# A change to a kernel

A Trainium2 kernel in raw Bass. Each change is traced through the code before it is run; then its result is given, and at the end why.

## The inputs

The reference program's inputs, by name, type and shape:

~~~text
x: float32 [2, 2048, 512]
ctx_1024: float32 [2, 128, 512]
mask_Bx1x1xS2_ik0: int32 [2, 1, 1, 128]
mask_1x1xSxS2_ik0: int32 [1, 1, 2048, 128]
g_xattn: float32 [1]
g_ffn: float32 [1]
L0_xattn_Wq: float32 [512, 512]
L0_xattn_bq: float32 [512]
L0_xattn_Wk: float32 [512, 512]
L0_xattn_bk: float32 [512]
L0_xattn_Wv: float32 [512, 512]
L0_xattn_bv: float32 [512]
L0_ffn_router: float32 [512, 8]
L0_ffn_experts_gate: float32 [8, 512, 256]
L0_ffn_experts_up: float32 [8, 512, 256]
L0_ffn_experts_down: float32 [8, 256, 512]
L0_ffn_shared_gate: float32 [512, 512]
L0_ffn_shared_up: float32 [512, 512]
L0_ffn_shared_down: float32 [512, 512]
~~~

## The kernel

This version passes the check below. Parts that the changes do not touch are left out, as marked.

~~~python
from contextlib import ExitStack
import concourse.bass as bass
import numpy as np
from concourse import mybir
F32, F16 = mybir.dt.float32, mybir.dt.float16
I32, U32 = mybir.dt.int32, mybir.dt.uint32
# ... lines 7 to 13 stand in the diff
H, D = 16, 32
NX, DX, DS, TOP = 8, 256, 512, 2
TOK = B * S
NT = TOK // P
EC = E // P
HG = H // EC
REGION = TOK
# ... lines 21 to 28 left out
TINY = 2.0 ** -100
EXPONENT = 0x7F800000
def build(nc, x, ctx_t, pad, sub, gates, wq_t, wk_t, wv_t, bq, bk, bv, router, w_gu, w_down, s_gu, s_down, out):
# ... lines 32 to 40 left out
    with ExitStack() as ctx:
        def sb(name, shape, dt=F32):
            return ctx.enter_context(nc.sbuf_tensor(name, shape, dt))
        def sems(names):
            return [ctx.enter_context(nc.semaphore(n)) for n in names.split()]
        bank = [ctx.enter_context(nc.psum_tensor(f"bank{i}", [P, 512], F32)) for i in range(8)]
        CH = 2048
        EXPERT_CHUNKS, SHARED_CHUNKS = NX * EC * 2 * DX // CH, EC * 2 * DS // CH
        CHUNKS = EXPERT_CHUNKS + SHARED_CHUNKS
        XD = DX // P * E
        DOWN_CHUNKS = NX * XD // CH
        ALL_CHUNKS = CHUNKS + DOWN_CHUNKS
        weights = sb("weights", [P, ALL_CHUNKS * CH])
        gu = weights[:, :].bitcast(F16)
        DOWN_AT = CHUNKS * 2 * CH
        def raw(i):
            return weights[:, bass.ds((i + 1) * CH, CH)]
        def halves(i):
            return [gu[:, bass.ds((2 * i + k) * CH, CH)] for k in range(2)]
# ... lines 60 to 65 left out
        ident = sb("ident", [P, P])
        ident16 = sb("ident16", [P, P], F16)
        before = sb("before", [P, P], F16)
        ones = sb("ones", [P, P], F16)
        pad_raw = sb("pad_raw", [P, B, T], I32)
        pad_bias = sb("pad_bias", [P, B, T])
        pad_keep = sb("pad_keep", [P, B, T])
        gate_raw = sb("gate_raw", [P, 2])
        gate = sb("gate", [P, 2])
        bq_s = sb("bq_s", [P, EC])
        bk_s = sb("bk_s", [P, EC])
# ... lines 77 to 84 stand in the diff
        region_at = sb("region_at", [P, NX])
        token_no = sb("token_no", [P, HALF, B], I32)
        step_at = sb("step_at", [P, NT])
        upto_e = sb("upto_e", [P, NX, NX])
        slot_no = sb("slot_no", [P, SLOTS])
        zeros_i = sb("zeros_i", [P, LISTS // P], I32)
        seen = sb("seen", [P, NX], F16)
        prob_all = sb("prob_all", [P, NT * TOP])
        row_list = sb("row_list", [P, NT * TOP])
        row_all = sb("row_all", [P, NT * TOP], U32)
        slot_row = sb("slot_row", [P, SLOTS], I32)
        slot_expert = sb("slot_expert", [P, SLOTS], I32)
        ARENA = 21 * 1024
        arena = sb("arena", [P, ARENA])
# ... lines 99 to 112 left out
        last_raw = arena[:, top[0] - 4 * E:top[0]]
# ... lines 114 to 182 left out
        f_h_lo = [carve(DS // 2).bitcast(F16) for _ in range(2)]
        f_top = carve(1)
        f_size = [carve(1) for _ in range(4)]
        f_scale = [carve(1) for _ in range(2)]
        f_back = [carve(1) for _ in range(4)]
        f_ht = carve(DS).bitcast(F16)
        f_c0, f_c1, f_c2 = carve(E), carve(E), carve(E)
# ... lines 190 to 196 stand in the diff
        id_here, xg_here = (sems(f"{n}0 {n}1 {n}2 {n}3") for n in ("id_here", "xg_here"))
# ... lines 198 to 205 stand in the diff
        s_done, max_done, shift_done, exp_done, pt_done, pt_ready, av_done, neg_done = sems(
            "s_done max_done shift_done exp_done pt_done pt_ready av_done neg_done")
        inv_done, attn_done = sems("inv_done0 inv_done1"), sems("attn_done0 attn_done1")
        x1_ready, ln2_stats, ln2_mv, ln2_eps, ln2_std, xn2_ready = sems(
            "x1_ready ln2_stats ln2_mv ln2_eps ln2_std xn2_ready")
        x2t_done, x2t_hi_ready, x2t_ready, logits_done, logit_max, logit_shift, r_exp_done, r_inv_done, r_top_done = sems(
            "x2t_done x2t_hi_ready x2t_ready logits_done logit_max logit_shift r_exp_done r_inv_done r_top_done")
        r_idx_done, first_done, chosen_done, rank_done, at_row_done, row_f_done, row_ready, tok_ready, seen_done, seen_zero = sems(
            "r_idx_done first_done chosen_done rank_done at_row_done row_f_done row_ready tok_ready seen_done seen_zero")
        pass1_over, counts_done, scale_step, plan_step, plan_ready = sems(
            "pass1_over counts_done scale_step plan_step plan_ready")
        gt_done, g_hi_ready, g_lo_ready, gu_done, g_act_ready, g_h_ready, g_top_done, g_size_done, g_scale_done, g_h_hi_done, g_h_lo_done, g_ht_done, g_ht_ready, gd_done, g_y_ready = sems(
            "gt_done g_hi_ready g_lo_ready gu_done g_act_ready g_h_ready g_top_done g_size_done g_scale_done g_h_hi_done g_h_lo_done g_ht_done g_ht_ready gd_done g_y_ready")
        f_idx_ready, fu_done, f_act_ready, f_h_ready, f_top_done, f_size_done, f_scale_done, f_h_hi_done, f_h_lo_done, f_ht_done, f_ht_ready, fd_done, f_c0_done, f_c1_done, f_c2_done, f_out_ready = sems(
# ... lines 220 to 232 left out
        def pipeline(eng, body, total, lag, span=2, beside=None, inside=None, head=0, start=0):
            head = max(head, lag + 2 + span - 1) // span
            def written_out(its):
                for it in its:
                    body(it // span, it % span)
                    if beside is not None:
                        beside(it)
            written_out(range(start, head * span))
            with eng.Fori(head, total // span) as J:
                for v in range(span):
                    body(J, v)
                    if inside is not None:
                        inside(J, v)
            written_out(range(total // span * span, total + lag))
# ... lines 247 to 249 left out
        LAG1, LAG2, LAG3, SPAN2 = 8, 4, 4, 4
        SPLIT_STEP = 1
        HEAD1 = 12
        peak_order = [i for pair in zip(range(CHUNKS), range(CHUNKS, ALL_CHUNKS)) for i in pair] + list(range(DOWN_CHUNKS, CHUNKS))
        PEAK_AT, peak_counts = 2, [2, 2, 2, 2, 2, 1, 1, 1, 1]
        def found_at(it):
# ... lines 256 to 261 stand in the diff
        def down_raw(i):
            return raw(i) if i < ALL_CHUNKS - 1 else last_raw
        w_gu_flat = w_gu.rearrange("p x c n -> p (x c n)")
        s_gu_flat = s_gu.rearrange("p c n -> p (c n)")
        w_down_flat = w_down.rearrange("p x c n -> p (x c n)")
        def chunk_src(i):
            if i >= CHUNKS:
                return w_down_flat[:, (i - CHUNKS) * CH:(i - CHUNKS + 1) * CH]
            n = EXPERT_CHUNKS
            return w_gu_flat[:, i * CH:(i + 1) * CH] if i < n else s_gu_flat[:, (i - n) * CH:(i - n + 1) * CH]
        assert NT // 2 - SPLIT_J == CHUNKS
        block = ctx.enter_context(nc.Block())
        @block.sync
        def _(sp):
            sp.dma_start(ctx_s, ctx_t).then_inc(kv_in, 16)
            sp.dma_start(wk_s, wk_t).then_inc(kv_in, 16)
            for dst, src in ((gate_raw[:, :], gates), (bq_s[:, :], bq), (bk_s[:, :], bk), (bv_s, bv),
                             (router_s[:, :, :], router), (pad_raw[:, :, :], pad)):
                sp.dma_start(dst, src).then_inc(small_in, 16)
            sp.dma_start(wq_raw, wq_t.rearrange("p c n -> p (c n)")).then_inc(wq_in, 16)
            sp.dma_start(wv_s, wv_t).then_inc(v_in, 16)
            def body(J, v):
                n, j, u = tile(J, v, 6)
                if live(n, NT):
                    sp.wait_ge(x1_ready, n + 1)
                    sp.dma_start(x1_dram[bass.ds(j * P + u * S, P), :], x1[u]).then_inc(x1_out[u], 16)
                n, j, u = tile(J, v, 7)
                if live(n, NT):
                    sp.wait_ge(xn2_ready, n + 1)
                    sp.dma_start(xn_dram[bass.ds(j * P + u * S, P), :], xn2[u]).then_inc(xn2_out[u], 16)
                    sp.wait_ge(x2t_ready, n + 1)
                    sp.dma_start(xt_dram[bass.ds(n, 1)].rearrange("a p d -> (a p) d"), x2t[u]).then_inc(x2t_out[u], 16)
                n, j, u = tile(J, v, 0)
                if live(n, NT):
                    need(sp, xn_ready, n - 1)
                    sp.dma_start(x_in[u], x_tiles[bass.ds(j + u * HALF, 1)].rearrange("a p d -> (a p) d")).then_inc(x_here[u], 16)
                    if u == 0:
                        need(sp, sub_set, j)
                        sp.dma_start(sub_raw, sub_tiles[bass.ds(j, 1)].rearrange("a p d -> (a p) d")).then_inc(sub_here, 16)
                n, j, u = tile(J, v, 4)
                if live(n, NT):
                    need(sp, x1_ready, n - 1)
                    sp.dma_start(x_res[u], x_tiles[bass.ds(j + u * HALF, 1)].rearrange("a p d -> (a p) d")).then_inc(res_here[u], 16)
# ... lines 305 to 311 stand in the diff
                sp.wait_ge(xn2_out[u], 16 * HALF)
                sp.wait_ge(x2t_out[u], 16 * HALF)
                sp.wait_ge(rows_out[u], 16 * TOP * HALF)
            sp.wait_ge(plan_ready, 1)
            sp.drain().then_inc(pass1_over, 1)
            sp.wait_ge(pass1_over, 5)
            def body2(J, v):
                s, j, u = tile(J, v, 0, 4, SPAN2)
                if live(s, SLOTS):
                    need(sp, xg_here[u], 16 * j)
                    r = sp.value_load(slot_row[0:1, bass.ds(s, 1)], min_val=0, max_val=LISTS - P)
                    sp.dma_start(id_in[u], list_dram[bass.ds(r, P), :]).then_inc(id_here[u], 16)
            def body3(J, v):
                n, j, u = tile(J, v, 0)
                if live(n, NT):
                    need(sp, fu_done, n - 1)
                    sp.dma_start(f_x[u], xt_dram[bass.ds(n, 1)].rearrange("a p d -> (a p) d")).then_inc(f_x_here[u], 16)
                n, j, u = tile(J, v, 2)
                if live(n, NT):
                    need(sp, f_out_ready, n - 1)
                    sp.dma_start(f_x1[u], x1_dram[bass.ds(j * P + u * S, P), :]).then_inc(f_x1_here[u], 16)
            def beside2(it):
                if it == 3:
                    sp.wait_ge(prep_lo, 1 + ALL_CHUNKS)
                    sp.dma_start(swd_raw, s_down.rearrange("p c n -> p (c n)")).then_inc(swd_in, 16)
                if it >= SLOTS:
                    body3((it - SLOTS) // 2, (it - SLOTS) % 2)
            pipeline(sp, body2, SLOTS, LAG2, SPAN2, beside=beside2)
            pipeline(sp, body3, NT, LAG3, start=LAG2)
        @block.gpsimd
        def _(pool):
            g = nc.gpsimd
            g.memset(ident[:, :], 0.0).then_inc(pool_set, 1)
            g.memset(ones[:, :], 1.0).then_inc(pool_set, 1)
# ... lines 346 to 352 stand in the diff
            g.affine_select(out=before[:, :], in_=ones[:, :], compare_op=ALU.is_gt, fill=0.0, base=0,
                            pattern=[[1, P]], channel_multiplier=-1).then_inc(const_set, 1)
            g.iota(expert_no[:, :], [[1, NX]], base=0, channel_multiplier=0, allow_small_or_imprecise_dtypes=True).then_inc(const_set, 1)
            g.iota(region_at[:, :], [[REGION, NX]], base=0, channel_multiplier=0, allow_small_or_imprecise_dtypes=True).then_inc(const_set, 1)
            g.iota(token_no[:, :, :], [[P, HALF], [S, B]], base=0, channel_multiplier=1).then_inc(const_set, 1)
            g.iota(step_at[:, :], [[P, NT]], base=0, channel_multiplier=0, allow_small_or_imprecise_dtypes=True).then_inc(const_set, 1)
            g.iota(slot_no[:, :], [[1, SLOTS]], base=0, channel_multiplier=0, allow_small_or_imprecise_dtypes=True).then_inc(const_set, 1)
            g.iota(upto_e[:, :, :], [[1, NX], [-1, NX]], base=0, channel_multiplier=0, allow_small_or_imprecise_dtypes=True).then_inc(const_set, 1)
            pool.wait_ge(small_in, 96)
            pool.wait_ge(const_set, 8)
            g.tensor_scalar(upto_e[:, :, :], upto_e[:, :, :], 0.0, None, ALU.is_ge).then_inc(const_set, 1)
# ... lines 364 to 371 stand in the diff
                def shift(k):
                    n, j, u = tile(J, v, 3)
                    if live(n, NT):
                        pool.wait_ge(max_done, group(n, k))
                        sc = score[u].rearrange("p (h t) -> p h t", h=H)[:, k * HG:(k + 1) * HG, :]
                        mx = peaks_of[u][:, k * HG:(k + 1) * HG].unsqueeze(2).to_broadcast([P, HG, T])
# ... lines 378 to 380 left out
                if live(n, NT):
                    if u == 0:
                        hold(pool, pool_passed, (sub_here, 16 * (j + 1)))
                        g.tensor_scalar(sub_bias, sub_raw, 0.0, MASKED, ALU.is_equal, ALU.mult).then_inc(sub_set, 1)
                    pool.wait_ge(sub_set, j + 1)
                    need(pool, max_done, group(n - 2, EC - 1))
                    g.tensor_tensor(mask_bias[u], sub_bias, pad_keep[:, u, :], ALU.mult).then_inc(mask_half, 1)
# ... lines 388 to 399 left out
                if live(n, NT):
# ... lines 401 to 405 left out
                    g.tensor_scalar(norm[u][:, 2:3], mv[u][:, 0:1], norm[u][:, 1:2], -1.0, ALU.mult, ALU.mult).then_inc(ln1_norm, 1)
                n, j, u = tile(J, v, 8)
                if live(n, NT):
                    need(pool, rows_out[u], 16 * TOP * j)
                    g.tensor_copy(tok_i[u], token_no[:, :, :].rearrange("p j b -> p (j b)")[:, bass.ds(n, 1)]).then_inc(tok_ready, 1)
                    hold(pool, pool_passed, (tok_ready, n + 1), (row_ready, n + 1))
# ... lines 412 to 422 stand in the diff
                s, j, u = tile(J, v, 0, 4, SPAN2)
                if live(s, SLOTS):
                    hold(pool, pool_passed, (gt_done, s - 3), (id_here[u], 16 * (j + 1)))
                    g.indirect_dma_start(xg[u], None, xn_dram, bass.IndirectOffsetOnAxis(ap=id_in[u], axis=0)).then_inc(xg_here[u], 16)
            def body3(J, v):
                n, j, u = tile(J, v, 1)
                if live(n, NT):
                    need(pool, f_y_here[u], 16 * TOP * j)
                    for k in range(TOP):
                        g.tensor_copy(f_idx[u][k], row_all[:, bass.ds(n * TOP + k, 1)]).then_inc(f_idx_ready, 1)
                    hold(pool, pool_passed, (f_idx_ready, n * TOP + TOP), (f_c2_done, n - 1))
# ... lines 434 to 442 stand in the diff
                if it >= SLOTS:
                    body3((it - SLOTS) // 2, (it - SLOTS) % 2)
            pipeline(pool, body2, SLOTS, LAG2, SPAN2, beside=beside2)
            pipeline(pool, body3, NT, LAG3, start=LAG2)
        @block.scalar
        def _(act):
            a = nc.scalar
            act.wait_ge(small_in, 96)
# ... lines 451 to 459 stand in the diff
                if live(n, NT):
                    act.wait_ge(xt_done, n + 1)
                    need(act, q_done, n)
                    a.activation(x_hi, bank[0][:, :], ACT.Copy, scale=X_SCALE).then_inc(hi_ready, 1)
                def take_probs(k):
                    n, j, u = tile(J, v, 4)
# ... lines 466 to 479 left out
                if live(n, NT):
                    act.wait_ge(logit_shift, n + 1)
                    need(act, r_idx_done, n)
                    a.activation(r_exp, bank[1][:, 0:NX], ACT.Exp, scale=w_back[:, 4:5], bias=logit_neg, accum_out=r_sum).then_inc(r_exp_done, 1)
# ... lines 484 to 506 left out
                if live(n, NT):
                    act.wait_ge(q_done, n + 1)
                    need(act, s_done, group(n - 2, EC - 1))
                    for c in range(EC):
                        last = a.activation(q_t[u][:, c * P:(c + 1) * P], bank[0][:, c * P:(c + 1) * P], ACT.Identity,
                                            scale=w_back[:, 0:1], bias=bq_s[:, c:c + 1])
                    last.then_inc(q_ready, 1)
            def beside(it):
                for i in found_at(it + 2):
                    if i >= CHUNKS:
                        act.dma_start(weights[:, i * CH:(i + 1) * CH], chunk_src(i)).then_inc(chunk_in[i], 16)
                        continue
                    if i == CHUNKS - 1:
                        act.wait_ge(peak_step, 2 * DOWN_CHUNKS)
# ... lines 521 to 534 stand in the diff
                    return
                i = J - SPLIT_J
                act.wait_ge(prep_lo, i + 1)
                a.activation(halves(i)[0], raw(i), ACT.Copy, scale=w_scale[:, 1:2]).then_inc(prep_hi, 1)
            pipeline(act, body, NT, LAG1, beside=beside, inside=inside, head=HEAD1)
            down_high(ALL_CHUNKS - 1)
            a.drain().then_inc(pass1_over, 1)
            act.wait_ge(pass1_over, 5)
            def body2(J, v):
# ... lines 544 to 549 left out
                if live(s, SLOTS):
                    act.wait_ge(g_y_ready, s + 1)
                    act.dma_start(y_dram[bass.ds(s * P, P), :], g_y[u]).then_inc(y_out[u], 16)
# ... lines 553 to 563 left out
                if live(s, SLOTS):
                    act.wait_ge(gu_done, s + 1)
                    need(act, g_h_ready, s - 1)
                    a.activation(g_act[u], bank[2 + u][:, 0:DX], ACT.Silu, scale=w_back[:, 1:2]).then_inc(g_act_ready, 1)
            def body3(J, v):
# ... lines 569 to 574 left out
                if live(n, NT):
                    act.wait_ge(f_out_ready, n + 1)
                    act.dma_start(out_tiles[bass.ds(j + u * HALF, 1)].rearrange("a p d -> (a p) d"), f_out[u]).then_inc(f_out_done[u], 16)
                n, j, u = tile(J, v, 2)
                if live(n, NT):
                    act.wait_ge(f_scale_done, n + 1)
                    need(act, f_ht_done, n - 1)
                    a.activation(f_h_hi[u], f_h[u], ACT.Copy, scale=f_scale[u]).then_inc(f_h_hi_done, 1)
                n, j, u = tile(J, v, 1)
                if live(n, NT):
                    act.wait_ge(fu_done, n + 1)
                    need(act, f_h_ready, n - 1)
# ... lines 587 to 593 stand in the diff
            pipeline(act, body2, SLOTS, LAG2, SPAN2, beside=beside2)
            pipeline(act, body3, NT, LAG3, start=LAG2)
            for u in range(2):
                act.wait_ge(f_out_done[u], 16 * HALF)
        @block.vector
# ... lines 599 to 626 stand in the diff
            d.scalar_tensor_tensor(wq[:, 1, :], wq_raw, w_scale[:, 0:1], wq[:, 0, :], ALU.mult, ALU.subtract).then_inc(prep_lo, 1)
            def keys_and_values():
                dve.wait_ge(small_in, 96)
                dve.wait_ge(kv_set, 1)
                for c in range(EC):
                    dve.wait_ge(kv_mm, 1)
                    for h in range(HG):
                        rows = slice(h * D, (h + 1) * D)
                        d.tensor_scalar(kbd[rows, :, c, h * T:(h + 1) * T], bank[c][rows, 0:B * T].rearrange("p (b t) -> p b t", b=B),
                                        bk_s[rows, c:c + 1], float(D) ** -0.5, ALU.add, ALU.mult)
                dve.wait_ge(kv_mm, 2)
# ... lines 638 to 640 left out
                last.then_inc(kv_set, 1)
            dve.wait_ge(gate_set, 2)
            dve.wait_ge(const_set, 11)
            dve.wait_ge(seen_zero, 1)
            def body(J, v):
# ... lines 646 to 655 left out
                def normalise(half, lag):
                    n, j, u = tile(J, v, lag)
                    if live(n, NT):
# ... lines 659 to 663 left out
                        d.tensor_tensor(attn[:, half * hs * D:(half + 1) * hs * D].rearrange("p (h d) -> p h d", h=hs), av[:, :, 0:D],
                                        inv.unsqueeze(2).to_broadcast([P, hs, D]), ALU.mult).then_inc(attn_done[half], 1)
# ... lines 666 to 670 left out
                if live(n, NT):
# ... lines 672 to 674 left out
                    d.tensor_scalar(xn2[u], x1[u], mv2[u][:, 0:1], norm2[u][:, 1:2], ALU.subtract, ALU.mult).then_inc(xn2_ready, 1)
                n, j, u = tile(J, v, 2)
                if live(n, NT):
                    dve.wait_ge(hi_ready, n + 1)
                    d.scalar_tensor_tensor(x_lo, bank[0][:, :], X_SCALE, x_hi, ALU.mult, ALU.subtract).then_inc(lo_ready, 1)
# ... lines 680 to 686 left out
                if live(n7, NT):
                    dve.wait_ge(logits_done, n7 + 1)
                    d.tensor_reduce(logit_top, bank[1][:, 0:NX], AX.X, ALU.max, negate=True).then_inc(logit_max, 1)
                    dve.wait_ge(logit_max, n7 + 1)
                    d.tensor_scalar(logit_neg, logit_top, w_back[:, 4:5], None, ALU.mult).then_inc(logit_shift, 1)
                maxima(1)
                normalise(1, 5)
                if live(n5, NT):
# ... lines 695 to 698 left out
                    d.scalar_tensor_tensor(x1[u5], attn, gate[:, 0:1], x_res[u5], ALU.mult, ALU.add).then_inc(x1_ready, 1)
# ... lines 700 to 709 left out
                if live(n, NT):
                    dve.wait_ge(max_done, group(n, EC - 1))
                    need(dve, exp_done, group(n - 1, EC - 1))
                    d.tensor_scalar(peaks_neg, peaks_of[u][:, H - HG:H], -1.0, None, ALU.mult).then_inc(neg_done, 1)
# ... lines 714 to 719 left out
                if live(n8, NT):
                    dve.wait_ge(at_row_done, n8 + 1)
                    d.tensor_tensor_reduce(junk[0], at_row, first[u8], 1.0, 0.0, ALU.mult, ALU.add, row_f[:, 0:1])
                    d.tensor_tensor_reduce(junk[1], at_row, second[u8], 1.0, 0.0, ALU.mult, ALU.add, row_f[:, 1:2]).then_inc(row_f_done, 1)
                if live(n7, NT):
# ... lines 725 to 728 left out
                    d.tensor_scalar(prob_all[:, bass.ds(n7 * TOP, TOP)], r_top[:, 0:TOP], r_inv, None, ALU.mult)
# ... lines 730 to 732 left out
                if live(n, NT):
                    dve.wait_ge(x2t_hi_ready, n + 1)
                    d.scalar_tensor_tensor(x2t[u][:, E:2 * E], bank[1][:, :], X_SCALE, x2t[u][:, 0:E], ALU.mult, ALU.subtract).then_inc(x2t_ready, 1)
# ... lines 736 to 738 left out
                if live(n8, NT):
# ... lines 740 to 742 left out
                    d.tensor_copy(row_list[:, bass.ds(n8 * TOP, TOP)], row_f)
# ... lines 744 to 747 left out
            def beside(it):
                def largest(i, w):
                    dve.wait_ge(chunk_in[i], 16)
                    d.tensor_reduce(peak[:, 1 + i:2 + i], w, AX.X, ALU.max, apply_absolute_value=True).then_inc(peak_step, 1)
                if it == 1:
                    keys_and_values()
                for i in found_at(it):
                    largest(i, raw(i) if i < CHUNKS else weights[:, i * CH:(i + 1) * CH])
                if it == PEAK_AT + len(peak_counts) - 1:
# ... lines 757 to 765 stand in the diff
                hi, lo = down_halves(i)
                dve.wait_ge(prep_hi, i + 2)
                d.scalar_tensor_tensor(lo, by_expert(down_raw(i)), w_scale[:, 2:3], hi, ALU.mult, ALU.subtract).then_inc(prep_lo, 1)
            def inside(J, v):
                if v != 1:
                    return
                i = J - SPLIT_J
                hi, lo = halves(i)
                dve.wait_ge(prep_hi, i + 2)
                d.scalar_tensor_tensor(lo, raw(i), w_scale[:, 1:2], hi, ALU.mult, ALU.subtract).then_inc(prep_lo, 1)
            pipeline(dve, body, NT, LAG1, beside=beside, inside=inside, head=HEAD1)
# ... lines 777 to 787 left out
            link(d.tensor_reduce(n_tiles, r3, AX.X, ALU.add))
            d.tensor_scalar(ahead, n_tiles, -float(P), float(REGION), ALU.mult, ALU.add)
            link(d.tensor_tensor(le, upto_e[:, :, :], n_tiles.unsqueeze(1).to_broadcast([P, NX, NX]), ALU.mult))
            link(d.tensor_reduce(upto, le, AX.X, ALU.add))
# ... lines 792 to 795 left out
            link(d.tensor_tensor(pn, p3, ahead.unsqueeze(1).to_broadcast([P, SLOTS, NX]), ALU.mult))
            link(d.tensor_reduce(row_sf, pn, AX.X, ALU.add))
            link(d.scalar_tensor_tensor(row_sf, slot_no[:, :], float(P), row_sf, ALU.mult, ALU.add))
            d.tensor_copy(slot_row[:, :], row_sf).then_inc(plan_ready, 1)
            link(d.tensor_reduce(expert_f, p3, AX.X, ALU.add))
# ... lines 801 to 805 left out
            link(d.tensor_tensor(l3, l3, ahead[:, 0:NX - 1].unsqueeze(1).to_broadcast([P, NT * TOP, NX - 1]), ALU.mult))
            link(d.tensor_reduce(row_slots, l3, AX.X, ALU.add))
            link(d.tensor_tensor(row_slots, row_list[:, :], row_slots, ALU.subtract))
            link(d.tensor_copy(row_all[:, :], row_slots))
            down_low(ALL_CHUNKS - 1)
            dve.wait_ge(pass1_over, 5)
            def body2(J, v):
                s, j, u = tile(J, v, 2, 2, SPAN2)
                if live(s, SLOTS):
                    dve.wait_ge(g_h_hi_done, s + 1)
                    need(dve, g_ht_done, s - 1)
                    d.scalar_tensor_tensor(g_h_lo[u], g_h[u], g_scale[u], g_h_hi[u], ALU.mult, ALU.subtract).then_inc(g_h_lo_done, 1)
                s, j, u = tile(J, v, 0, 2, SPAN2)
                if live(s, SLOTS):
                    dve.wait_ge(g_hi_ready, s + 1)
                    need(dve, gu_done, s - 1)
                    d.scalar_tensor_tensor(g_lo[u], bank[u][:, :], X_SCALE, g_hi[u], ALU.mult, ALU.subtract).then_inc(g_lo_ready, 1)
                s, j, u = tile(J, v, 3, 2, SPAN2)
                size = g_size[(v - 3) % 4]
                if live(s, SLOTS):
                    dve.wait_ge(gd_done, s + 1)
                    need(dve, y_out[u], 16 * j)
                    d.tensor_scalar(g_y[u], bank[6 + u][:, :], size, w_back[:, 2:3], ALU.mult, ALU.mult).then_inc(g_y_ready, 1)
                s, j, u = tile(J, v, 1, 2, SPAN2)
                size = g_size[(v - 1) % 4]
                if live(s, SLOTS):
                    dve.wait_ge(g_act_ready, s + 1)
                    need(dve, g_h_lo_done, s - 1)
                    d.scalar_tensor_tensor(g_h[u], bank[2 + u][:, DX:2 * DX], w_back[:, 1:2], g_act[u], ALU.mult, ALU.mult).then_inc(g_h_ready, 1)
                    dve.wait_ge(g_h_ready, s + 1)
                    d.tensor_reduce(g_top, g_h[u], AX.X, ALU.max, apply_absolute_value=True).then_inc(g_top_done, 1)
                    dve.wait_ge(g_top_done, s + 1)
                    d.tensor_scalar(size, g_top, TINY, 1.0 / H_TOP, ALU.max, ALU.mult).then_inc(g_size_done, 1)
                    dve.wait_ge(g_size_done, s + 1)
                    d.reciprocal(g_scale[u], size).then_inc(g_scale_done, 1)
            def body3(J, v):
                n, j, u = tile(J, v, 2)
                if live(n, NT):
                    dve.wait_ge(f_h_hi_done, n + 1)
                    need(dve, f_ht_done, n - 1)
                    d.scalar_tensor_tensor(f_h_lo[u], f_h[u], f_scale[u], f_h_hi[u], ALU.mult, ALU.subtract).then_inc(f_h_lo_done, 1)
                n, j, u = tile(J, v, 3)
                if live(n, NT):
                    dve.wait_ge(f_y_here[u], 16 * TOP * (j + 1))
                    d.tensor_scalar(f_c0, f_y[u][0], prob_all[:, bass.ds(n * TOP, 1)], None, ALU.mult).then_inc(f_c0_done, 1)
                    dve.wait_ge(fd_done, n + 1)
                    dve.wait_ge(f_c0_done, n + 1)
                    d.scalar_tensor_tensor(f_c1, bank[7][:, :], f_back[u], f_c0, ALU.mult, ALU.add).then_inc(f_c1_done, 1)
                    dve.wait_ge(f_c1_done, n + 1)
                    d.scalar_tensor_tensor(f_c2, f_y[u][1], prob_all[:, bass.ds(n * TOP + 1, 1)], f_c1, ALU.mult, ALU.add).then_inc(f_c2_done, 1)
# ... lines 856 to 858 left out
                    d.scalar_tensor_tensor(f_out[u], f_c2, gate[:, 1:2], f_x1[u], ALU.mult, ALU.add).then_inc(f_out_ready, 1)
                n, j, u = tile(J, v, 1)
                if live(n, NT):
                    dve.wait_ge(f_act_ready, n + 1)
                    need(dve, f_h_lo_done, n - 1)
                    d.scalar_tensor_tensor(f_h[u], bank[4 + u][:, :], w_back[:, 1:2], f_act[u], ALU.mult, ALU.mult).then_inc(f_h_ready, 1)
                    dve.wait_ge(f_h_ready, n + 1)
                    d.tensor_reduce(f_top, f_h[u], AX.X, ALU.max, apply_absolute_value=True).then_inc(f_top_done, 1)
                    dve.wait_ge(f_top_done, n + 1)
                    d.tensor_scalar(f_size[u], f_top, TINY, 1.0 / H_TOP, ALU.max, ALU.mult).then_inc(f_size_done, 1)
                    dve.wait_ge(f_size_done, n + 1)
                    d.tensor_scalar(f_back[u], f_size[u], w_back[:, 3:4], None, ALU.mult)
                    d.reciprocal(f_scale[u], f_size[u]).then_inc(f_scale_done, 1)
            def beside2(it):
                if it == 1:
# ... lines 874 to 880 stand in the diff
                if it >= SLOTS:
                    body3((it - SLOTS) // 2, (it - SLOTS) % 2)
            pipeline(dve, body2, SLOTS, LAG2, SPAN2, beside=beside2)
            pipeline(dve, body3, NT, LAG3, start=LAG2)
        @block.tensor
        def _(pe):
            t = nc.tensor
            def transposes(dst, src, count):
                for c in range(count):
                    last = t.transpose(dst[:, c * P:(c + 1) * P], src[:, c * P:(c + 1) * P],
                                       (ident16 if src.dtype == F16 else ident)[:, :])
                return last
            def split_product(dst, hi, lo, w_hi, w_lo, chunks=EC):
                for c in range(chunks):
                    rows = slice(c * P, (c + 1) * P)
                    t.matmul(dst, hi[:, rows], w_hi(c), start=(c == 0), stop=False)
# ... lines 897 to 902 stand in the diff
                    last = t.matmul(bank[co][:, 0:B * T], wk_s[:, ci, co * P:(co + 1) * P], ctx_s[:, ci, :],
                                    start=(ci == 0), stop=(ci == EC - 1))
            last.then_inc(kv_mm, 1)
            pe.wait_ge(v_in, 16)
            for b in range(B):
                for ci in range(EC):
                    last = t.matmul(bank[4 + b][:, :], ctx_s[:, ci, b * T:(b + 1) * T], wv_s[:, ci, :],
                                    start=(ci == 0), stop=(ci == EC - 1))
            last.then_inc(kv_mm, 1)
            pe.wait_ge(const_set, 11)
            pe.wait_ge(kv_set, 2)
            pe.wait_ge(prep_lo, 1)
            pe.wait_ge(router_lo, 1)
            def body(J, v):
                n, j, u = tile(J, v, 2)
                if live(n, NT):
                    pe.wait_ge(xn_ready, n + 1)
                    need(pe, q_ready, n)
                    transposes(bank[0], xn[u], EC).then_inc(xt_done, 1)
                def scores(k):
                    n, j, u = tile(J, v, 3)
                    if live(n, NT):
                        pe.wait_ge(q_ready, n + 1)
# ... lines 926 to 934 left out
                def mix_values(k):
                    n, j, u = tile(J, v, 4)
                    if live(n, NT):
# ... lines 938 to 940 left out
                        for h in range(HG):
                            at = (k % 2 * HG + h) * (D + 1)
                            last = t.matmul(bank[6 + half][:, at:at + D + 1], probs_t[k % 2][:, h * P:(h + 1) * P],
                                            vaug[:, u, k * HG + h, :], start=True, stop=True)
                        last.then_inc(av_done, 1)
                def queries(chunks):
                    n, j, u = tile(J, v, 2)
                    if live(n, NT):
                        pe.wait_ge(lo_ready, n + 1)
                        for co in chunks:
                            dst = bank[0][:, co * P:(co + 1) * P]
                            for ci in range(EC):
                                at = ci * E + co * P
                                xs = slice(ci * P, (ci + 1) * P)
                                t.matmul(dst, wq[:, 0, at:at + P], x_hi[:, xs], start=(ci == 0), stop=False)
                                t.matmul(dst, wq[:, 0, at:at + P], x_lo[:, xs], start=False, stop=False)
                                last = t.matmul(dst, wq[:, 1, at:at + P], x_hi[:, xs], start=False, stop=(ci == EC - 1))
# ... lines 958 to 984 left out
                    pe.wait_ge(chosen_done, n + 1)
                    need(pe, seen_done, n)
                    ranks = bank[1][:, RANK_AT:RANK_AT + NX]
                    t.matmul(ranks, before[:, :], chosen[u], start=True, stop=False)
                    t.matmul(ranks, ones[:, :], seen[:, :], start=False, stop=True).then_inc(rank_done, 1)
                if live(n6, NT):
# ... lines 991 to 997 stand in the diff
            t.drain().then_inc(pass1_over, 1)
            pe.wait_ge(pass1_over, 5)
            pe.wait_ge(prep_lo, 1 + CHUNKS)
            pe.wait_ge(plan_ready, 2)
            def body2(J, v):
                s, j, u = tile(J, v, 3, 2, SPAN2)
# ... lines 1004 to 1015 left out
                if live(s, SLOTS):
                    e = pe.value_load(slot_expert[0:1, bass.ds(s, 1)], min_val=0, max_val=NX - 1)
# ... lines 1018 to 1020 left out
                    split_product(bank[2 + u][:, :], g_hi[u], g_lo[u],
                                  lambda c: gu[:, bass.ds(e * (2 * CH) + c * w, w)],
                                  lambda c: gu[:, bass.ds(e * (2 * CH) + (CH + c * w), w)]).then_inc(gu_done, 1)
                s, j, u = tile(J, v, 3, 2, SPAN2)
                if live(s, SLOTS):
                    e = pe.value_load(slot_expert[0:1, bass.ds(s, 1)], min_val=0, max_val=NX - 1)
                    pe.wait_ge(g_ht_ready, s + 1)
                    need(pe, g_y_ready, s - 1)
                    if isinstance(s, int) and s == 0:
                        pe.wait_ge(prep_lo, 1 + ALL_CHUNKS)
                    split_product(bank[6 + u][:, :], g_ht[:, 0:DX], g_ht[:, DX:2 * DX],
                                  lambda c: gu[:, bass.ds(e * (2 * XD) + (DOWN_AT + c * E), E)],
                                  lambda c: gu[:, bass.ds(e * (2 * XD) + (DOWN_AT + XD + c * E), E)], DX // P).then_inc(gd_done, 1)
            def shared(c, part, half):
                at = (2 * c + part) * DS
                return gu[:, bass.ds((2 * (EXPERT_CHUNKS + at // CH) + half) * CH + at % CH, DS)]
            def body3(J, v):
# ... lines 1038 to 1049 left out
                        last = split_product(bank[2 + 2 * part + u][:, :], f_x[u][:, 0:E], f_x[u][:, E:2 * E],
                                             lambda c: shared(c, part, 0), lambda c: shared(c, part, 1))
                    last.then_inc(fu_done, 1)
                n, j, u = tile(J, v, 3)
                if live(n, NT):
                    pe.wait_ge(f_ht_ready, n + 1)
                    need(pe, f_c1_done, n)
# ... lines 1057 to 1062 stand in the diff
                    pe.wait_ge(g_ht_ready, SLOTS)
                if it == SLOTS + 3:
                    pe.wait_ge(g_y_ready, SLOTS)
                    pe.wait_ge(prep_lo, 2 + ALL_CHUNKS)
                if it >= SLOTS:
                    body3((it - SLOTS) // 2, (it - SLOTS) % 2)
            pipeline(pe, body2, SLOTS, LAG2, SPAN2, beside=beside2)
            pipeline(pe, body3, NT, LAG3, start=LAG2)
# ... lines 1071 to 1106 left out
~~~

## The check

Each version is built for the chip and then run in the instruction-level simulator with its race detector on. The run must end, and the outputs must be finite and agree with the reference within bounds. A version can fail by a data race, a semaphore race, a deadlock, NaN or inf, wrong values, a read of memory that it has not written, or a refusal by the build. The simulator fills memory that was never written with NaN and refuses most reads of bytes that still belong to an earlier tile.

## Change 1, to the kernel above

~~~diff
--- before.py
+++ after.py
@@ -7,7 +7,6 @@
 ALU = mybir.AluOpType
 ACT = mybir.ActivationFunctionType
 AX = mybir.AxisListType
-RMAX = bass.bass_isa.ReduceOp.max
 P = 128
 B, S, E = 2, 2048, 512
 T = 128
@@ -77,8 +76,10 @@
         router_s = sb("router_s", [P, EC, NX])
         router_w = sb("router_w", [P, 2, EC, NX], F16)
         half_power = sb("half_power", [P, 1])
-        peak = sb("peak", [P, 20])
-        peak_all = sb("peak_all", [P, 5])
+        peak = sb("peak", [P, P])
+        peak_top = sb("peak_top", [P, 1])
+        peak_diag = sb("peak_diag", [P, P])
+        ones_f = sb("ones_f", [P, P])
         w_scale = sb("w_scale", [P, 5])
         w_back = sb("w_back", [P, 5])
         expert_no = sb("expert_no", [P, NX])
@@ -190,7 +191,6 @@
         f_out = [carve(E) for _ in range(2)]
         small_in, kv_in, v_in, wq_in, swd_in = sems("small_in kv_in v_in wq_in swd_in")
         chunk_in = sems(" ".join(f"chunk_in{i}" for i in range(ALL_CHUNKS)))
-        again_in = sems(" ".join(f"again_in{i}" for i in range(DOWN_CHUNKS)))
         x_here, res_here, xn2_out, x2t_out, x1_out, rows_out = (
             sems(f"{n}0 {n}1") for n in ("x_here", "res_here", "xn2_out", "x2t_out", "x1_out", "rows_out"))
         sub_here, list_zero = sems("sub_here list_zero")
@@ -198,8 +198,8 @@
         y_out = sems("y_out0 y_out1")
         f_x_here, f_x1_here, f_y_here, f_out_done = (sems(f"{n}0 {n}1") for n in ("f_x_here", "f_x1_here", "f_y_here", "f_out_done"))
         dve_passed, pool_passed, peak_step = sems("dve_passed pool_passed peak_step")
-        const_set, pool_set, peak_set, scale_set, prep_hi, prep_lo, kv_mm, kv_set, gate_set, router_hi, router_lo = sems(
-            "const_set pool_set peak_set scale_set prep_hi prep_lo kv_mm kv_set gate_set router_hi router_lo")
+        const_set, pool_set, peak_set, peak_moved, diag_ready, scale_set, prep_hi, prep_lo, kv_mm, kv_set, gate_set, router_hi, router_lo = sems(
+            "const_set pool_set peak_set peak_moved diag_ready scale_set prep_hi prep_lo kv_mm kv_set gate_set router_hi router_lo")
         ln1_stats, ln1_mv, ln1_eps, ln1_std, ln1_norm, xn_ready = sems("ln1_stats ln1_mv ln1_eps ln1_std ln1_norm xn_ready")
         xt_done, hi_ready, lo_ready, q_done, q_ready = sems("xt_done hi_ready lo_ready q_done q_ready")
         sub_set, mask_half, mask_set = sems("sub_set mask_half mask_set")
@@ -256,6 +256,7 @@
             k = it - PEAK_AT
             return peak_order[sum(peak_counts[:max(k, 0)]):sum(peak_counts[:max(k + 1, 0)])]
         SPLIT_J = HEAD1 // 2
+        SPREAD_IT = HEAD1 - 1
         def split_beside(it):
             k = it - NT
             return range(CHUNKS + k * SPLIT_STEP, CHUNKS + min((k + 1) * SPLIT_STEP, DOWN_CHUNKS - 1)) if k >= 0 else []
@@ -305,7 +306,7 @@
             def beside(it):
                 if it == NT + 1:
                     sp.wait_ge(xt_done, NT)
-                    sp.dma_start(last_raw, chunk_src(ALL_CHUNKS - 1)).then_inc(again_in[-1], 16)
+                    sp.dma_start(last_raw, chunk_src(ALL_CHUNKS - 1)).then_inc(chunk_in[-1], 16)
             pipeline(sp, body, NT, LAG1, beside=beside, head=HEAD1)
             for u in range(2):
                 sp.wait_ge(x1_out[u], 16 * HALF)
@@ -346,7 +347,9 @@
             g.memset(half_power[:, :], -0.5).then_inc(pool_set, 1)
             g.memset(zeros_i[:, :], 0).then_inc(pool_set, 1)
             g.memset(seen[:, :], 0.0).then_inc(seen_zero, 1)
-            pool.wait_ge(pool_set, 4)
+            g.memset(ones_f[:, :], 1.0).then_inc(pool_set, 1)
+            g.memset(peak[:, :], 0.0).then_inc(pool_set, 1)
+            pool.wait_ge(pool_set, 6)
             pool.dma_start(list_dram.rearrange("(p n) a -> p (n a)", p=P), zeros_i[:, :]).then_inc(list_zero, 16)
             g.affine_select(out=ident[:, :], in_=ident[:, :], compare_op=ALU.not_equal, fill=1.0, base=0,
                             pattern=[[-1, P]], channel_multiplier=1).then_inc(const_set, 1)
@@ -364,8 +367,6 @@
             g.tensor_scalar(pad_bias[:, :, :], pad_raw[:, :, :], 0.0, MASKED, ALU.is_equal, ALU.mult).then_inc(const_set, 1)
             pool.wait_ge(const_set, 10)
             g.tensor_scalar(pad_keep[:, :, :], pad_bias[:, :, :], 0.0, None, ALU.is_equal).then_inc(const_set, 1)
-            pool.wait_ge(peak_set, 1)
-            g.partition_all_reduce(peak_all[:, 0:5:4], peak[:, 0:20:19], P, RMAX).then_inc(scale_set, 1)
             pool.wait_ge(const_set, 11)
             pool.wait_ge(list_zero, 16)
             def body(J, v):
@@ -412,11 +413,7 @@
                     for k in range(TOP):
                         g.indirect_dma_start(list_dram, bass.IndirectOffsetOnAxis(ap=row_i[u][:, k:k + 1], axis=0),
                                              tok_i[u], None).then_inc(rows_out[u], 16)
-            def beside(it):
-                if it == CHUNKS:
-                    pool.wait_ge(peak_set, 2)
-                    g.partition_all_reduce(peak_all[:, 1:3], peak[:, 16:18], P, RMAX).then_inc(scale_set, 1)
-            pipeline(pool, body, NT, LAG1, beside=beside, head=HEAD1)
+            pipeline(pool, body, NT, LAG1, head=HEAD1)
             g.drain().then_inc(pass1_over, 1)
             pool.wait_ge(pass1_over, 5)
             def body2(J, v):
@@ -434,9 +431,6 @@
                     for k in range(TOP):
                         g.indirect_dma_start(f_y[u][k], None, y_dram, bass.IndirectOffsetOnAxis(ap=f_idx[u][k], axis=0)).then_inc(f_y_here[u], 16)
             def beside2(it):
-                if it == 2:
-                    pool.wait_ge(peak_set, 3)
-                    g.partition_all_reduce(peak_all[:, 3:4], peak[:, 18:19], P, RMAX).then_inc(scale_set, 1)
                 if it == SLOTS + 1:
                     for u in range(2):
                         pool.wait_ge(y_out[u], 16 * ((SLOTS + 1 - u) // 2))
@@ -451,9 +445,9 @@
             a.activation(gate[:, :], gate_raw[:, :], ACT.Tanh).then_inc(gate_set, 1)
             act.wait_ge(const_set, 1)
             a.activation(ident16[:, :], ident[:, :], ACT.Copy).then_inc(gate_set, 1)
-            act.wait_ge(scale_set, 3)
+            act.wait_ge(scale_set, 1)
             a.activation(wq[:, 0, :], wq_raw, ACT.Copy, scale=w_scale[:, 0:1]).then_inc(prep_hi, 1)
-            act.wait_ge(scale_set, 5)
+            act.wait_ge(scale_set, 2)
             a.activation(router_w[:, 0], router_s[:, :, :], ACT.Copy, scale=w_scale[:, 4:5]).then_inc(router_hi, 1)
             def body(J, v):
                 n, j, u = tile(J, v, 2)
@@ -521,14 +515,14 @@
                     act.dma_start(raw(i), chunk_src(i)).then_inc(chunk_in[i], 16)
                 if it == CHUNKS:
                     for i in range(CHUNKS, ALL_CHUNKS - 1):
-                        act.dma_start(raw(i), chunk_src(i)).then_inc(again_in[i - CHUNKS], 16)
+                        act.dma_start(raw(i), chunk_src(i)).then_inc(chunk_in[i], 16)
                 if it == HEAD1 - 1:
-                    act.wait_ge(scale_set, 10)
+                    act.wait_ge(scale_set, 4)
                 for i in split_beside(it):
                     down_high(i)
             def down_high(i):
                 act.wait_ge(prep_lo, i + 1)
-                act.wait_ge(again_in[i - CHUNKS], 16)
+                act.wait_ge(chunk_in[i], 32)
                 a.activation(down_halves(i)[0], by_expert(down_raw(i)), ACT.Copy, scale=w_scale[:, 2:3]).then_inc(prep_hi, 1)
             def inside(J, v):
                 if v != 0:
@@ -587,7 +581,7 @@
                     a.activation(f_act[u], bank[2 + u][:, :], ACT.Silu, scale=w_back[:, 1:2]).then_inc(f_act_ready, 1)
             def beside2(it):
                 if it == 4:
-                    act.wait_ge(scale_set, 13)
+                    act.wait_ge(scale_set, 5)
                     a.activation(swd[:, 0, :], swd_raw, ACT.Copy, scale=w_scale[:, 3:4]).then_inc(prep_hi, 1)
                 if it >= SLOTS:
                     body3((it - SLOTS) // 2, (it - SLOTS) % 2)
@@ -599,28 +593,40 @@
         def _(dve):
             d = nc.vector
             d.memset(kbd, 0.0).then_inc(kv_set, 1)
+            dve.wait_ge(pool_set, 6)
             d.memset(vaug[:, :, :, D:D + 1], 1.0)
             dve.wait_ge(wq_in, 16)
             d.tensor_reduce(peak[:, 0:1], wq_raw, AX.X, ALU.max, apply_absolute_value=True)
             dve.wait_ge(small_in, 96)
             d.tensor_reduce(peak[:, 19:20], router_s[:, :, :].rearrange("p c n -> p (c n)"), AX.X, ALU.max, apply_absolute_value=True).then_inc(peak_set, 1)
-            scales = [0]
-            def scale_of(i, at):
-                dve.wait_ge(scale_set, at)
-                d.tensor_scalar(w_back[:, i:i + 1], peak_all[:, i:i + 1], TINY, None, ALU.max).then_inc(scale_set, 1)
-                dve.wait_ge(scale_set, at + 1)
+            scales, scaled = [0], [0]
+            SPREAD_AT = 256
+            def spread_peaks(b, k):
+                dve.wait_ge(peak_moved, 2 * k - 1)
+                d.tensor_reduce(peak_top[:, :], bank[b][:, 0:P], AX.X, ALU.max).then_inc(scale_step, 1)
+                scales[0] += 1
+                dve.wait_ge(scale_step, scales[0])
+                d.tensor_scalar(peak_diag[:, :], ident[:, :], peak_top[:, :], None, ALU.mult).then_inc(diag_ready, 1)
+                dve.wait_ge(peak_moved, 2 * k)
+            def scale_of(i, b, col):
+                d.tensor_scalar(w_back[:, i:i + 1], bank[b][:, SPREAD_AT + col:SPREAD_AT + col + 1], TINY, None, ALU.max).then_inc(scale_step, 1)
+                scales[0] += 1
+                dve.wait_ge(scale_step, scales[0])
                 bits = w_back[:, i:i + 1].bitcast(I32)
                 d.tensor_scalar(bits, bits, EXPONENT, None, ALU.bitwise_and).then_inc(scale_step, 1)
                 scales[0] += 1
-                dve.wait_ge(scale_step, 2 * scales[0] - 1)
+                dve.wait_ge(scale_step, scales[0])
                 d.reciprocal(w_scale[:, i:i + 1], w_back[:, i:i + 1]).then_inc(scale_step, 1)
-                dve.wait_ge(scale_step, 2 * scales[0])
+                scales[0] += 1
+                dve.wait_ge(scale_step, scales[0])
                 back = 1.0 / W_TOP if i in (2, 3) else 1.0 / (W_TOP * X_SCALE)
                 d.tensor_scalar(w_back[:, i:i + 1], w_back[:, i:i + 1], back, None, ALU.mult)
                 d.tensor_scalar(w_scale[:, i:i + 1], w_scale[:, i:i + 1], W_TOP, None, ALU.mult).then_inc(scale_set, 1)
-                dve.wait_ge(scale_set, at + 2)
-            scale_of(0, 1)
-            scale_of(4, 3)
+                scaled[0] += 1
+                dve.wait_ge(scale_set, scaled[0])
+            spread_peaks(6, 1)
+            scale_of(0, 6, 0)
+            scale_of(4, 6, 19)
             dve.wait_ge(router_hi, 1)
             d.scalar_tensor_tensor(router_w[:, 1], router_s[:, :, :], w_scale[:, 4:5], router_w[:, 0], ALU.mult, ALU.subtract).then_inc(router_lo, 1)
             dve.wait_ge(prep_hi, 1)
@@ -757,9 +763,10 @@
                     dve.wait_ge(peak_step, ALL_CHUNKS)
                     d.tensor_reduce(peak[:, 16:17], peak[:, 1:1 + CHUNKS], AX.X, ALU.max)
                     d.tensor_reduce(peak[:, 17:18], peak[:, 1 + CHUNKS:1 + ALL_CHUNKS], AX.X, ALU.max).then_inc(peak_set, 1)
-                if it == HEAD1 - 1:
-                    scale_of(1, 6)
-                    scale_of(2, 8)
+                if it == SPREAD_IT:
+                    spread_peaks(0, 2)
+                    scale_of(1, 0, 16)
+                    scale_of(2, 0, 17)
                 for i in split_beside(it):
                     down_low(i)
             def down_low(i):
@@ -874,7 +881,8 @@
                     dve.wait_ge(swd_in, 16)
                     d.tensor_reduce(peak[:, 18:19], swd_raw, AX.X, ALU.max, apply_absolute_value=True).then_inc(peak_set, 1)
                 if it == 3:
-                    scale_of(3, 11)
+                    spread_peaks(4, 3)
+                    scale_of(3, 4, 18)
                 if it == 5:
                     dve.wait_ge(prep_hi, 2 + ALL_CHUNKS)
                     d.scalar_tensor_tensor(swd[:, 1, :], swd_raw, w_scale[:, 3:4], swd[:, 0, :], ALU.mult, ALU.subtract).then_inc(prep_lo, 1)
@@ -897,6 +905,14 @@
                     t.matmul(dst, hi[:, rows], w_lo(c), start=False, stop=False)
                     last = t.matmul(dst, lo[:, rows], w_hi(c), start=False, stop=(c == chunks - 1))
                 return last
+            def turn_peaks(b, k):
+                pe.wait_ge(peak_set, k)
+                t.transpose(bank[b][:, 0:P], peak[:, :], ident[:, :]).then_inc(peak_moved, 1)
+                pe.wait_ge(diag_ready, k)
+                t.matmul(bank[b][:, 256:256 + P], ones_f[:, :], peak_diag[:, :], start=True, stop=True).then_inc(peak_moved, 1)
+            pe.wait_ge(const_set, 1)
+            pe.wait_ge(pool_set, 6)
+            turn_peaks(6, 1)
             pe.wait_ge(kv_in, 32)
             for co in range(EC):
                 for ci in range(EC):
@@ -991,7 +1007,12 @@
                     last = split_product(bank[1][:, 0:NX], x2t[u6][:, 0:E], x2t[u6][:, E:2 * E],
                                          lambda c: router_w[:, 0, c, :], lambda c: router_w[:, 1, c, :])
                     last.then_inc(logits_done, 1)
-            pipeline(pe, body, NT, LAG1, head=HEAD1)
+            def beside(it):
+                if it == SPREAD_IT:
+                    pe.wait_ge(q_ready, it - 1)
+                    turn_peaks(0, 2)
+                    pe.wait_ge(scale_set, 4)
+            pipeline(pe, body, NT, LAG1, beside=beside, head=HEAD1)
             pe.wait_ge(seen_done, NT)
             pe.wait_ge(q_ready, NT)
             t.matmul(bank[0][:, 0:NX], ones[:, :], seen[:, :], start=True, stop=True).then_inc(counts_done, 1)
@@ -1057,6 +1078,8 @@
                     split_product(bank[7][:, :], f_ht[:, 0:DS], f_ht[:, DS:2 * DS],
                                   lambda c: swd[:, 0, c * E:(c + 1) * E], lambda c: swd[:, 1, c * E:(c + 1) * E], DS // P).then_inc(fd_done, 1)
             def beside2(it):
+                if it == 2:
+                    turn_peaks(4, 3)
                 if it == SLOTS + 1:
                     pe.wait_ge(g_h_ready, SLOTS)
                 if it == SLOTS + 2:
~~~

### Trace

1. The diff, in order.
   - `RMAX` goes. `peak` widens to [128,128]; `peak_top`, `peak_diag` and `ones_f` are new in SBUF; `peak_all` goes.
   - `again_in` goes and `chunk_in[i]` is used twice. `peak_moved` and `diag_ready` are new semaphores. `SPREAD_IT = HEAD1 - 1`.
   - SP: the `last_raw` load increments `chunk_in[-1]`.
   - GpSimd: two memsets are added, `pool_set` goes to 6, and three `partition_all_reduce` calls go with their waits.
   - ACT: `scale_set` thresholds become 1, 2, 4, 5, and the reload wait becomes `chunk_in[i]` at 32.
   - DVE: `spread_peaks` and a rewritten `scale_of` use banks 6, 0 and 4.
   - PE: `turn_peaks(6, 1)` at setup, `turn_peaks(0, 2)` at it 11, `turn_peaks(4, 3)` in `beside2` at it 2.

2. Sizes. EC = 4, `CHUNKS` = 8 + 2 = 10, `DOWN_CHUNKS` = 4, `ALL_CHUNKS` = 14. The new SBUF is about 1.5 KiB per partition. Lines 60 to 65 are left out, so the total cannot be formed; the growth is small. Semaphores fall by two net.

3. Who fills `peak` before the whole-tile transpose? `g.memset(peak[:, :], 0.0)` is the sixth `pool_set` increment (ident, ones, half_power, zeros_i, ones_f, peak). DVE waits `pool_set` 6 before its first reduce into `peak`, and PE waits 6 before `turn_peaks(6, 1)`. `ones_f` is the fifth. `ident` is covered on PE by `const_set` 1, and on DVE through `peak_moved` 1. No NaN column enters the transpose.

4. Is the arithmetic right? The transpose gives `bank[b][c, p] = peak[p, c]`; the max over p gives `peak_top[c]`; `ident * peak_top` is diagonal. `ones_f.T @ peak_diag` gives `peak_top[j]` on every partition at column 256 + j. `scale_of` reads columns 256+0, +19, +16, +17, +18, matching the peak columns. Only the exponent is kept. The operands of the transpose and the matmul are all fp32, and each DVE instruction has at most one PSUM tensor input. The values hold.

5. Can `chunk_in[10..13]` be met by mixed increments? `found_at` issues 0,10 / 1,11 / 2,12 / 3,13 first. Before chunk 9, ACT executes `act.wait_ge(peak_step, 2 * DOWN_CHUNKS)`, which is 8. By then DVE has waited `chunk_in[i], 16` for all four down chunks. ACT's reloads of 10 to 12 come at it 10, after that. SP's reload of 13 waits `xt_done` at NT, which follows DVE's `lo_ready` chain far past it 5. The first 16 has therefore landed, and been waited for, before the second begins; 32 means both. That suspicion is closed.

6. `scale_set` now rises once per `scale_of`: indices 0, 4, 1, 2, 3 give 1 to 5. ACT's thresholds 1, 2, 4, 5 match those. `scale_step` is followed by an exact count after each link. Reuse of `w_back` for an in-place AND is separated by waits.

7. Setup exchange, k = 1. PE waits `peak_set` 1 and transposes (`peak_moved` 1); DVE reduces bank 6 and writes the diagonal (`diag_ready` 1); PE multiplies (`peak_moved` 2); DVE reads. DVE's steps before it need only `pool_set`, `wq_in` and `small_in`, none of which depend on PE. It completes.

8. Pass-1 exchange, k = 2. DVE sets `peak_set` 2 at it 2 + 9 - 1 = 10. PE at it 11 has already issued its body of it 11, as has DVE before its `beside(11)`. Is bank 0 free? Tile n = 9 uses it at lag 2, and `pe.wait_ge(q_ready, 10)` covers ACT's read of it. PE then waits `scale_set` 4 before reusing bank 0. Both halves sit at the same iteration number, so DVE's body of it 11 can be fed by PE's body of it 11. ACT's lag at its `q_ready` line is left out. Nothing printed breaks this exchange.

9. Pass-2 exchange, k = 3. Here the iteration numbers differ: PE runs `turn_peaks(4, 3)` at `it == 2`, while DVE runs `spread_peaks(4, 3)` at `it == 3`. Can PE stay in it 2 until DVE reaches the end of it 3? `turn_peaks` contains `pe.wait_ge(diag_ready, k)` with k = 3, and the third `diag_ready` increment is made only inside DVE's `spread_peaks(4, 3)`.

10. The iterations are run by hand. `pipeline` calls `body(it // span, it % span)` and then `beside(it)`. With lag 4 and span 4, head = 9 // 4 = 2, so iterations 0 to 7 are written out.
    - DVE `beside2(1)`: waits `swd_in`. SP issues that load at its it 3 after `prep_lo` 15, and SP's first four list loads wait on no earlier gather. `peak_set` reaches 3.
    - PE `body2` of it 2, then `beside2(2)`: `peak_set` 3 is met, the transpose goes out, `peak_moved` reaches 5, and PE waits for `diag_ready` 3.
    - DVE `body2` of it 2, then `beside2(2)`, which has nothing to do.
    - DVE `body2` of it 3, lag 0, s = 3: `dve.wait_ge(g_hi_ready, s + 1)`, so 4, before reading `bank[u]` with u = 1.
    - `g_hi` for slot 3 is ACT's high half of that transposed bank, gated by the PE transposes that count `gt_done`.

11. Could PE have transposed slot 3 before its `beside2(2)`? Those PE lines are left out, but the index bounds them: `tile(J, v, lag, ...)` gives s = it - lag, as `size = g_size[(v - 3) % 4]` for lag 3 shows. The printed lags run from 0 to 3. At it 2 the largest slot is 2, and with lag 0 slot 3 comes at it 3. An earlier transpose would need a negative lag, which would omit slot 0. PE therefore cannot supply `gt_done` for slot 3 while it stands in `beside2(2)`.

12. Could ACT or another engine release either side? ACT's `g_hi_ready` 4 needs PE's bank contents for slot 3; the only writer of `diag_ready` is DVE. PE waits for DVE's it 3, and DVE's it 3 waits through ACT for PE's it 3. The cycle closes: PE(`diag_ready` 3) → DVE(`g_hi_ready` 4) → ACT → PE(`gt_done` 4). The replaced GpSimd reduce at it 2 needed only DVE's it 1, so it formed no such cycle. The Trainium skill, in its page on hangs, lists an unsatisfiable set of semaphore waits as a usual kernel-level cause, and its architecture overview says each engine has its own instruction stream, so PE cannot step past its wait.

13. Weighing. The early exchanges close on `peak_moved`, `diag_ready` and `q_ready`, and the merged `chunk_in` closes on `peak_step` 8. The cycle in pass 2 holds on every schedule, since it follows from program order alone. The forecast is a stop early in the second pass, with PE, DVE and ACT waiting on each other.

Verdict before the run: it deadlocks (chance of passing: 5 in 100).

### Result

The version deadlocked.

~~~text
DeadlockException: Deadlock detected!
simulate(): machine quiescent with 20 timeline(s) still parked — deadlock:
  Core 0: PE waits for DVE, DVE waits for ACT, ACT waits for PE.
  The program has branches, so an instruction said to be still to come may never run.
  Core 0: PE is stuck at I-6729 (Matmult, kernel.py:912): diag_ready (Sem158) is 2 and must be >= 3. DVE I-4007 (TensorScalarPtr, kernel.py:609) would add 1, but comes 10 instructions after I-3989, where DVE is stuck.
  Core 0: DVE is stuck at I-3989 (TensorScalarPtr, kernel.py:824): g_h_hi_done (
~~~

## Trying a fix

Steps 9 to 12 found this fault. PE at I-6729 wants `diag_ready` 3 against 2. DVE is held at I-3989 on `g_h_hi_done`, where the message is cut, before I-4007. PE's exchange must move to it 3, and bank 4 must be held through `scale_set` 5.

~~~diff
--- before.py
+++ after.py
@@ -1079,6 +1079,7 @@
                                   lambda c: swd[:, 0, c * E:(c + 1) * E], lambda c: swd[:, 1, c * E:(c + 1) * E], DS // P).then_inc(fd_done, 1)
             def beside2(it):
-                if it == 2:
+                if it == 3:
                     turn_peaks(4, 3)
+                    pe.wait_ge(scale_set, 5)
                 if it == SLOTS + 1:
                     pe.wait_ge(g_h_ready, SLOTS)
~~~

PE issues its whole body of it 3 before waiting for `diag_ready` 3, so ACT and DVE can finish theirs. The down product of slot 0 already waits for `g_ht_ready` 1. The `scale_set` 5 wait keeps PE off the bank until DVE has read it, and DVE reaches that count with nothing further from PE. The risk is a left-out use of bank 4 for slot 1. Chance of passing: 86 in 100.

The patched version passed the check.

The pass confirms that PE's exchange closes at it 3 in the simulator (the patched version was not run on a chip). The patch cures the fault. "must move to it 3" is too strong: the DVE half's place is the other candidate. "bank 4 must be held through `scale_set` 5" guesses at left-out users of the bank. No run tested that wait alone, so the pass does not show that it is needed. The try's reason "so ACT and DVE can finish theirs" also rests on left-out lines; the pass settles it for the simulator.

## Why change 1 failed

A blocking exchange must sit where neither engine, before it makes its increment in that exchange, needs work, directly or through a third engine, that the other issues after its own wait for that increment. Here DVE's body of it 3 comes before its third `diag_ready` increment and needs, through ACT, work that PE issues after its wait in `beside2(2)`. The rule comes from the code: each half waits for the other's increment in the middle.

Before the change, GpSimd did the reduce and DVE's `scale_of` waited only for its count. PE had no part in it, so PE's stream ran on and kept ACT and DVE fed.

A chip would hang too (not run): the engines take their own streams in order, and the Trainium skill on hangs names unsatisfiable semaphore waits as a cause.

The trace in hindsight. The forecast was right. Step 9 decided it, by setting PE's `it == 2` against DVE's `it == 3` and finding the only writer of `diag_ready` 3.

Step 10 picks the wrong blocked wait: "lag 0, s = 3" with `g_hi_ready` 4. DVE's `body2` begins with the lag 2 piece, slot 1, and the message puts DVE at `g_h_hi_done`, before that line. Step 12 repeats it in "DVE(`g_hi_ready` 4)"; its three engines are right. The message is cut before it names ACT's wait, so its last link, "PE(`gt_done` 4)", is not shown by the run.

Steps 10 to 12 rest on left-out ACT and PE lines for `gt_done`. The pass of the patched version settles for the simulator the doubt over ACT's unseen lag in step 8, and steps 3 to 7 as well.

To carry over. When a two-engine blocking handshake is inserted into software-pipelined loops, check that what each engine must finish before its increment needs no work, directly or through a third engine, that the peer issues after its wait for that increment. Start with the first piece of the body.
